# A change to a kernel

A Trainium2 kernel in Tile. Each change is traced through the code before it is run; then its result is given, and at the end why.

## The inputs

From the reference program:

~~~python
kernel_name = 'mk_adaln_ffn_d4_seqx_r4_280c99'
~~~

The reference program's inputs, by name, type and shape:

~~~text
x: float32 [32, 64, 512]
itok_B_1_198: int32 [32]
itok_B_0_7: int32 [32]
itok_B_0_6: int32 [32]
itok_Bx257_0_4111: int32 [32, 257]
itok_B_37_3939: int32 [32]
L0_cond_weights: float32 [200, 64, 64]
L0_ffn_ln1_w: float32 [512]
L0_ffn_ln2_w: float32 [512]
L0_ffn_kv_d_w: float32 [512, 128]
L0_ffn_q_d_w: float32 [512, 128]
L0_ffn_k_u_w: float32 [128, 256]
L0_ffn_v_u_w: float32 [128, 512]
L0_ffn_q_u_w: float32 [128, 256]
L0_ffn_rope_k_w: float32 [512, 256]
L0_ffn_rope_q_w: float32 [128, 256]
L0_ffn_o_w: float32 [512, 512]
L0_ffn_sh_gate: float32 [512, 256]
L0_ffn_sh_up: float32 [512, 256]
L0_ffn_sh_down: float32 [256, 512]
L0_ffn_r_gate: float32 [7, 512, 256]
L0_ffn_r_up: float32 [7, 512, 256]
L0_ffn_r_down: float32 [7, 256, 512]
L0_ffn_router_w: float32 [512, 7]
L0_ffn_router_b: float32 [7]
L1_cond_weights: float32 [8, 64, 64]
L1_ffn_gate_w: float32 [32, 512]
L1_ffn_gate_b: float32 [32]
L1_ffn_w_gate: float32 [32, 512, 256]
L1_ffn_b_gate: float32 [32, 256]
L1_ffn_w_up: float32 [32, 512, 256]
L1_ffn_b_up: float32 [32, 256]
L1_ffn_w_down: float32 [32, 256, 512]
L1_ffn_b_down: float32 [32, 512]
L2_cond_W: float32 [512, 512]
L2_cond_A: float32 [8, 16, 512]
L2_cond_Bm: float32 [8, 512, 16]
L2_cond_scalings: float32 [8]
L2_ffn_gamma: float32 [512]
L2_ffn_beta: float32 [512]
L2_ffn_mu: float32 [512, 16, 128]
L2_ffn_scale: float32 [1]
L2_ffn_W1: float32 [16, 512, 128]
L2_ffn_b1: float32 [16, 128]
L2_ffn_W2: float32 [16, 128, 512]
L2_ffn_b2: float32 [16, 512]
L3_cond_Wq: float32 [512, 512]
L3_cond_Wk: float32 [256, 512]
L3_cond_Wv: float32 [256, 512]
L3_cond_Wo: float32 [512, 512]
L3_cond_q_norm_scale: float32 [64]
L3_cond_k_norm_scale: float32 [64]
L3_cond_k_blocks: float32 [4112, 4, 16, 64]
L3_cond_v_blocks: float32 [4112, 4, 16, 64]
L3_ffn_weight: float32 [512, 512]
L3_ffn_bias: float32 [512]
~~~

## The kernel

This version passes the check below. Parts that the changes do not touch are left out, as marked.

~~~python
from contextlib import ExitStack
from functools import partial
from types import SimpleNamespace
import numpy as np
import concourse.bass as bass
import concourse.tile as tile
from concourse import mybir
F32 = mybir.dt.float32
BF16 = mybir.dt.bfloat16
F16 = mybir.dt.float16
I32 = mybir.dt.int32
U32 = mybir.dt.uint32
# ... lines 13 to 15 left out
PSUM = bass.MemoryType.PSUM
DRAM = bass.MemoryType.DRAM
P = 128
B, T, D = 32, 64, 512
NT = B * T // P
N = B * T
NEG = -1.0e30
MAGIC = 12582912.0
# ... lines 24 to 26 left out
WB = 4
# ... lines 28 to 36 left out
LEAD = 3
# ... lines 38 to 48 left out
NK = KB * BLK
CH = NK // 3
_GROUPS = ("cst", "cst01", "cst3", "cst1", "cst1s")
def _spread():
    sel, at = [], FIXED1 * 320 // P
# ... lines 54 to 119 left out
def _chunks(w):
    c = w.shape[0] // P
    return w.reshape(c, P, w.shape[1]).transpose(1, 0, 2)
def _layout(i):
    a = {}
    for k, group in _consts().items():
        a[k] = np.concatenate(list(group.values()), 1)
# ... lines 127 to 130 left out
    a["cond0"] = np.stack((c0[:, 0], c0[:, 1, ::-1]), 1).reshape(NT, 2).T
    a["cond1"] = i["itok_B_0_7"].reshape(NT, 2).T
    a["adapt"] = i["itok_B_0_6"].reshape(1, B)
    a["kvlen2"] = i["itok_B_37_3939"].reshape(NT, 2).T
    a["kvlen"] = i["itok_B_37_3939"].reshape(1, B)
    a["table"] = i["itok_Bx257_0_4111"]
    a["wc0"] = i["L0_cond_weights"].reshape(-1, 64)
    a["wc1"] = i["L1_cond_weights"].reshape(-1, 64)
    a["ln1"] = i["L0_ffn_ln1_w"].reshape(4, P).T
    a["ln2"] = i["L0_ffn_ln2_w"].reshape(4, P).T
    a["w_lat"] = np.concatenate([_chunks(i["L0_ffn_kv_d_w"]), _chunks(i["L0_ffn_q_d_w"])], 2)
# ... lines 142 to 144 left out
    a["w_kr"] = _chunks(i["L0_ffn_rope_k_w"])
    v = i["L0_ffn_v_u_w"].reshape(P, 8, 2, 32)
    a["w_v"] = v.transpose(0, 2, 1, 3).reshape(P, D)
    a["w_o"] = _chunks(i["L0_ffn_o_w"])
    a["w_sh"] = np.concatenate([_chunks(i["L0_ffn_sh_gate"]), _chunks(i["L0_ffn_sh_up"])], 2)
    a["w_shd"] = _chunks(i["L0_ffn_sh_down"])
    a["w_r0"] = _chunks(i["L0_ffn_router_w"])
    a["b_r0"] = i["L0_ffn_router_b"].reshape(1, E0)
    def experts(gate, up, down, *more):
        e = gate.shape[0]
        g = gate.reshape(e, 4, P, 256).transpose(0, 2, 1, 3).reshape(e * P, 1024)
        u = up.reshape(e, 4, P, 256).transpose(0, 2, 1, 3).reshape(e * P, 1024)
        d = down.reshape(e, 2, P, D).transpose(0, 2, 1, 3).reshape(e * P, 1024)
        more = [m.reshape(e, 2, P).transpose(0, 2, 1).reshape(e * P, 2) for m in more]
        return np.concatenate([g, u, d, *more], 1)
    a["w_e0"] = experts(i["L0_ffn_r_gate"], i["L0_ffn_r_up"], i["L0_ffn_r_down"])
    a["w_r1"] = _chunks(i["L1_ffn_gate_w"].T)
    a["b_r1"] = i["L1_ffn_gate_b"].reshape(E1, 1)
    a["w_e1"] = experts(
        i["L1_ffn_w_gate"], i["L1_ffn_w_up"], i["L1_ffn_w_down"], i["L1_ffn_b_gate"], i["L1_ffn_b_up"]
# ... lines 165 to 171 stand in the diff
    a["beta"] = i["L2_ffn_beta"].reshape(1, D)
    a["scale2"] = i["L2_ffn_scale"].reshape(1, 1)
    a["mu"] = _chunks(i["L2_ffn_mu"].reshape(D, 2048))
    a["mu_s"] = i["L2_ffn_mu"].reshape(D, 2048).T
    a["w1"] = i["L2_ffn_W1"].reshape(16, 4, P, P).transpose(2, 1, 0, 3).reshape(P, 4, 2048)
    a["b1"] = i["L2_ffn_b1"].reshape(1, 2048)
# ... lines 178 to 182 left out
    a["w_q3"] = _chunks(wq.T)
    a["w_kv3"] = _chunks(np.concatenate([i["L3_cond_Wk"], i["L3_cond_Wv"]], 0).T)
    a["w_o3"] = _chunks(i["L3_cond_Wo"].T.reshape(2, 2, 2, 64, D).transpose(0, 2, 1, 3, 4).reshape(D, D))
# ... lines 186 to 191 left out
    a["w_i8"] = _chunks(i["L3_ffn_weight"])
    a["bias3"] = i["L3_ffn_bias"].reshape(1, D)
    return {k: np.ascontiguousarray(v) for k, v in a.items()}
class Ordered:
    def __init__(self, g, engine):
        self.g, self.engine = g, engine
    def __getattr__(self, name):
        issue = getattr(self.engine, name)
        def ordered(*args, **kw):
            ins = issue(*args, **kw)
# ... lines 202 to 204 left out
class Prog:
    def __init__(self, tc, a, ctx):
        self.tc, self.nc, self.a = tc, tc.nc, a
        self.const = ctx.enter_context(tc.tile_pool(name="const", bufs=1))
        self.dram = ctx.enter_context(tc.tile_pool(name="scratch", bufs=1, space=DRAM))
# ... lines 210 to 217 left out
    def constants(self, pool, group, later=False, **kw):
        if kw:
            n = self.a[group].shape[1]
# ... lines 221 to 224 left out
        at = 0
# ... lines 226 to 228 left out
    def c(self, name):
        return self.named[name]
    def load_x(self, pool, src, i, bufs, later=False, eng=None):
# ... lines 232 to 234 left out
    def dma(self, out, in_, eng=None, later=True):
        ins = (eng or self.nc.sync).dma_start(out=out, in_=in_)
        if later:
            self.tc.keep_in_program_order(ins)
# ... lines 239 to 255 left out
    def pin(self, ins):
        self.tc.keep_in_program_order(ins)
    def first(self, at, ins):
        if at == 0:
            self.pin(ins)
    def stream(self, name):
        return self.dram.tile([N, D], F32, name=name)
# ... lines 263 to 272 left out
    def load_bcast(self, pool, name, dt=F32, parts=P, eng=None, later=False):
        n = self.a[name].shape[1]
        t = pool.tile([parts, n], dt, name=f"bc_{name}")
        self.dma(t, self.a[name][0].partition_broadcast(parts), eng, later)
        return t
# ... lines 278 to 290 left out
    def gather(self, out, src, idx, bound=None, later=False):
        kw = {} if bound is None else dict(bounds_check=bound, oob_is_err=False)
        ins = self.nc.gpsimd.indirect_dma_start(
            out=out, out_offset=None, in_=src, in_offset=bass.IndirectOffsetOnAxis(ap=idx, axis=0), **kw
        )
        if later:
            self.tc.keep_in_program_order(ins)
    def transpose4(self, ps, pool, src, name, scale=None, bufs=None, keep=None, pin=False):
        nc = self.nc
        tp = ps.tile([P, 4, P], F32, name="tp", tag="tp", **({} if bufs is None else dict(bufs=bufs)))
# ... lines 301 to 310 left out
    def power(self, pool, src, which, name, pin=False):
        out = pool.tile(list(src.shape), F32, name=name)
        ins = self.nc.gpsimd.tensor_tensor(out, src, self.c(which)[:, : src.shape[1]], ALU.pow)
# ... lines 314 to 316 left out
    def rms_scaled(self, pool, src, name, pin=False):
# ... lines 318 to 340 left out
def layer0(g, w3, pool3):
    tc, nc, a = g.tc, g.nc, g.a
    with ExitStack() as ctx:
# ... lines 344 to 348 left out
        with ExitStack() as c1:
            wp = c1.enter_context(tc.tile_pool(name="l0w", bufs=1))
# ... lines 351 to 375 left out
            bank = ps.tile([P, 512], F32, name="tok", tag="tok", bufs=1)
# ... lines 377 to 409 left out
        w3["sb"] = ctx.enter_context(tc.tile_pool(name="l3p", bufs=1))
# ... lines 411 to 414 left out
class Shared:
    def __init__(self, g):
        self.g, self.ctx = g, ExitStack()
        self.pool = self.ctx.enter_context(
            g.tc.tile_pool(name="shared", bufs=1, side="right", reuse_waits="tile")
# ... lines 420 to 422 left out
    def pieces(self, sb, ps, todo, x):
        nc, w = self.g.held, self.w
        gus, sgs, ys, acts = {}, {}, {}, {}
        def up(i, q):
# ... lines 427 to 457 left out
class Front:
    def __init__(self, g, sb, ps, w, br, ln2, at, m, x, other, xs, shared):
        self.shared = shared
        self.g, self.sb, self.ps, self.w, self.br, self.ln2 = g, sb, ps, w, br, ln2
        self.at, self.m, self.x, self.other, self.xs = at, m, x, other, xs
# ... lines 463 to 470 left out
    def turn(self, src, dst, act, scale=None):
        nc = self.g.nc
        tp = self.ps.tile([P, 4, P], F32, name="tp", tag="one")
        for c in range(4):
            self.pe.transpose(tp[:, c, :], src[:, c * P : (c + 1) * P], self.g.ident)
        if scale is not None:
            nc.vector.tensor_tensor(dst, tp, scale.unsqueeze(2).to_broadcast([P, 4, P]), ALU.mult)
        elif act:
            nc.scalar.copy(dst, tp)
        else:
            nc.vector.tensor_copy(dst, tp)
# ... lines 482 to 488 left out
        g, nc, sb = self.g, self.g.nc, self.sb
# ... lines 490 to 533 left out
        g, nc, pe, sb, w = self.g, self.g.nc, self.pe, self.sb, self.w
# ... lines 535 to 573 left out
    def scores(self, i):
        g, nc, sb = self.g, self.g.nc, self.sb
        qT, kT = self.take(i, "qT", "kT")
        s = sb.tile([P, 16, 64], F32, name="s")
        mask = g.c("causal").unsqueeze(1).to_broadcast([P, 4, 64])
        for rr in range(2):
            sp = self.ps.tile([P, 2, D], F32, name="sp", tag="big", bufs=2)
            for r2 in range(2):
                q0 = 32 * (2 * rr + r2)
                for c in range(4):
                    for b in range(2):
                        cols = slice(64 * b, 64 * b + 64)
# ... lines 586 to 629 left out
        for odd in range(2):
# ... lines 631 to 648 left out
        nc, sb = self.g.nc, self.sb
# ... lines 650 to 655 left out
    def scaled(self, i):
# ... lines 657 to 706 left out
    def up(self, i, quarters):
# ... lines 708 to 743 left out
    def tail(self):
# ... lines 745 to 775 left out
        self.scaled(c)
        self.down_rows(a)
        self.up(b, (0,))
# ... lines 779 to 781 left out
        self.up(b, (1,))
# ... lines 783 to 789 left out
        self.up(b, (2, 3))
# ... lines 791 to 793 left out
        self.up(c, (0, 1, 2))
# ... lines 795 to 797 left out
        self.up(c, (3,))
# ... lines 799 to 803 left out
def ffn(g, sb, ps, xT, wg, wu, wd, act, bias):
    nc = g.nc
    gu = ps.tile([P, 4, P], F32, name="gu", tag="mm")
    for j, wj in enumerate((wg, wu)):
        for ic in range(2):
            for c in range(4):
                nc.tensor.matmul(
                    gu[:, 2 * j + ic, :], wj[:, c, ic * P : (ic + 1) * P], xT[:, c, :], start=c == 0, stop=c == 3
# ... lines 812 to 819 left out
def l0_expert(g, sb, hT, gate, up, bias):
    nc = g.nc
    sg = sb.tile(list(gate.shape), F32, name="sg")
    nc.scalar.activation(sg, gate, AF.Sigmoid)
    nc.vector.scalar_tensor_tensor(sg, gate, 0.125, sg, ALU.mult, ALU.mult)
# ... lines 825 to 835 stand in the diff
    nc.vector.tensor_tensor(hT, up_, ga, ALU.mult)
class Moe:
    ranked = False
    def __init__(self, g, ctx, keep, E, K, caps, V, wname, wlen, act, scale, bias=None):
        self.g, self.keep, self.E, self.K, self.caps, self.V = g, keep, E, K, caps, V
        self.C = caps[0]
        self.wname, self.wlen, self.act, self.scale = wname, wlen, act, scale
        self.bias = bias
        tc = g.tc
        self.tiles = sum(caps) // P
        self.rows = g.stream(f"rows{E}")
        self.ys = g.ys[E]
        self.slot = g.const.tile([P, NT, K], I32, name=f"slot{E}")
# ... lines 849 to 855 left out
        self.stok = keep.tile([P, self.tiles], I32, name=f"stok{E}")
        self.wp = ctx.enter_context(tc.tile_pool(name=f"ew{E}", bufs=WB - 1, reuse_waits="tile"))
        self.wts, self.bds = {}, {}
# ... lines 859 to 867 left out
        ):
            at = 0
            for k, size in enumerate(sizes):
                col = 0
                while col < size:
# ... lines 873 to 876 left out
                    parts[at // P].append((k, col, row, n))
# ... lines 878 to 883 left out
    def weights(self, e, behind=False):
        if e < self.E and e not in self.wts:
            pool = self.more if e % WB == WB - 1 else self.wp
            t = pool.tile([P, self.wlen], F32, name="wt")
            if behind:
                self.g.pin(self.g.nc.vector.memset(t[0:1, 0:1], 0.0))
            self.ask_weights(t, e)
            self.wts[e] = t
# ... lines 892 to 898 stand in the diff
        self.g.dma(t, self.g.a[self.wname][e * P : (e + 1) * P, :])
    def ask_bias(self, t, e):
        self.g.dma(t, self.g.a[self.bias][e].partition_broadcast(P))
    def limit(self, sb, hot):
        return float(self.C)
    def begin(self, sb, bank, at):
        nc, iota = self.g.nc, self.g.c("iota")[:, 0 : self.E]
        self.bank, self.at = bank, at
# ... lines 907 to 909 left out
    def mark(self, sb, sl, slot, ov, i, n, tiles, bufs=1):
        nc, iota, K = self.g.nc, self.g.c("iota"), self.K
        ai = sb.tile([P, n, K], I32, name=f"ai{n}")
# ... lines 913 to 915 left out
        row = sb.tile([P, n, K], F32, name=f"row{n}")
        nc.vector.scalar_tensor_tensor(row, tl, -float(P), sl, ALU.mult, ALU.add)
# ... lines 918 to 921 left out
        for o, w, v in ((a_, tiles, tl), (b_, P, row)):
            nc.vector.tensor_tensor(
                o, iota[:, 0:w].unsqueeze(1).to_broadcast([P, n * K, w]),
                v.rearrange("p n k -> p (n k)").unsqueeze(2).to_broadcast([P, n * K, w]), ALU.is_equal,
# ... lines 926 to 938 left out
    def put(self, sb, i, n):
# ... lines 940 to 942 left out
        shape = [P, n, K, E]
        hot = sb.tile(shape, F32, name=f"hot{n}")
        nc.vector.tensor_tensor(
            hot, g.c("iota")[:, 0:E].unsqueeze(1).unsqueeze(1).to_broadcast(shape),
            fi.unsqueeze(3).to_broadcast(shape), ALU.is_equal,
# ... lines 948 to 953 left out
        at = self.at[:, 0 : n * E].rearrange("p (n e) -> p n e", n=n)
# ... lines 955 to 987 left out
    def ready(self, ctx):
        self.xp = ctx.enter_context(self.g.tc.tile_pool(name=f"ex{self.E}", bufs=8, reuse_waits="tile"))
        self.more = ctx.enter_context(self.g.tc.tile_pool(name=f"em{self.E}", bufs=1, reuse_waits="tile"))
# ... lines 991 to 1002 left out
    def beyond(self):
# ... lines 1004 to 1008 left out
        with tc.If(n > 0), ExitStack() as ctx:
# ... lines 1010 to 1024 left out
            stok = sb.tile([P, V], I32, name="vtok")
# ... lines 1026 to 1028 left out
            for i in range(NT):
                fi, place = self.chosen[:, i, :], self.place[:, i, :]
                hot = sb.tile([P, K, E], F32, name="vhot")
                nc.vector.tensor_tensor(
                    hot, iota[:, 0:E].unsqueeze(1).to_broadcast([P, K, E]),
                    fi.unsqueeze(2).to_broadcast([P, K, E]), ALU.is_equal,
# ... lines 1035 to 1043 left out
                if isinstance(cap, float):
# ... lines 1045 to 1049 left out
                ai = sb.tile([P, 1, K], I32, name="vai")
                nc.vector.tensor_copy(ai, at)
                d = sb.tile([P, K], F32, name="vd")
                nc.vector.scalar_tensor_tensor(d, a0, float(self.tiles * P), own, ALU.add, ALU.subtract)
# ... lines 1054 to 1065 left out
            eid = sb.tile([P, V], F32, name="eid")
            nc.vector.tensor_reduce(eid, past, AX.X, ALU.add)
            nc.vector.tensor_scalar(eid, eid, float(E - 1), None, ALU.min)
            if self.bias:
                each = sb.tile([P, V], I32, name="eidi")
                nc.vector.tensor_copy(each, eid)
# ... lines 1072 to 1078 stand in the diff
                xT = g.transpose4(ps, sb, xr, "vxT", self.scale)
                wg, wu, wd, bias = self.parts(wt)
                y = ffn(g, sb, ps, xT, wg, wu, wd, self.act, bias)
                yo = sb.tile([P, D], F32, name="vyo", bufs=2)
                if self.bias:
                    bd = sb.tile([P, D], F32, name="vbd", bufs=1)
                    g.gather(bd, g.a[self.bias], each[:, t : t + 1])
                    nc.vector.tensor_tensor(yo, y, bd, ALU.add)
                else:
                    g.evac(yo, y)
                r = (self.tiles + t) * P
                nc.sync.dma_start(out=self.ys[r : r + P, :], in_=yo)
    def starts(self, start):
        self.g.nc.vector.tensor_scalar(start, start, float(P), -float(self.C), ALU.mult, ALU.add)
    def parts(self, wt):
        return (
            wt[:, 0:1024].rearrange("p (c f) -> p c f", c=4), wt[:, 1024:2048].rearrange("p (c f) -> p c f", c=4),
            wt[:, 2048:3072].rearrange("p (c f) -> p c f", c=2), wt[:, 3072:] if self.wlen > 3072 else None,
        )
    def run(self, xs, per_tile):
# ... lines 1099 to 1104 left out
        with ExitStack() as ctx:
# ... lines 1106 to 1116 left out
            def turn(t):
                tp = ps.tile([P, 4, P], F32, name="tp", tag="tp")
                for c in range(4):
                    follow(nc.tensor.transpose(tp[:, c, :], xrs[t][:, c * P : (c + 1) * P], g.ident))
                for u, col, row, n in self.of_unit[t]:
                    if u not in xTs:
                        xTs[u] = sb.tile([P, 4, most], F32, name="xT", bufs=3)
                    out, src = xTs[u][:, :, col : col + n], tp[:, :, row : row + n]
                    if self.scale is None:
                        g.evac(out, src)
                    else:
                        nc.vector.tensor_tensor(
                            out, src, self.scale.unsqueeze(2).to_broadcast([P, 4, n]), ALU.mult
                        )
            def into(u, ic):
# ... lines 1132 to 1144 left out
                kw = dict(bias=None) if bias is None else dict(bias=bias[:, ic::2], bufs=2)
                self.act(g, sb, hTs[e][:, ic, at : at + n], *gu, **kw)
            def out_of(t):
# ... lines 1148 to 1155 left out
                yo = sb.tile([P, D], F32, name="yo", bufs=4)
                if self.bias:
                    for e, _, row, n in self.of_expert[t]:
                        r = slice(row, row + n)
                        nc.vector.tensor_tensor(yo[r], y[r], self.bds[e][r], ALU.add)
                else:
                    g.evac(yo, y)
                nc.sync.dma_start(out=self.ys[t * P : (t + 1) * P, :], in_=yo)
# ... lines 1164 to 1167 left out
            while turned < tiles_to(0):
                turn(turned)
# ... lines 1170 to 1172 left out
            for u in range(len(self.units)):
# ... lines 1174 to 1180 left out
                for ic in range(2):
                    for _ in into(u, ic):
                        if turned < tiles_to(u + 1):
                            turn(turned)
# ... lines 1185 to 1196 left out
                        self.weights(FIXED1)
            while done < self.tiles:
                out_of(done)
                done += 1
            if isinstance(per_tile, Side):
                per_tile.finish()
# ... lines 1203 to 1210 stand in the diff
        def fetch(pool, i, bufs):
# ... lines 1212 to 1225 stand in the diff
        return combined
class Ranked(Moe):
    ranked = True
    def begin(self, sb, ps):
        nc, g = self.g.nc, self.g
        nc.vector.memset(self.pre[:, 0], 0.0)
        self.iota = sb.tile([P, P, K1], F16, name="iota16", bufs=1)
        nc.vector.tensor_copy(self.iota, g.c("iota").unsqueeze(2).to_broadcast([P, P, K1]))
        self.table = ps.tile([TC1, P], F32, name="table", bufs=1)
        self.tok = self.keep.tile([TC1, P], F32, name="tokens1")
        self.room = self.keep.tile([P, 2, E1], F32, name="room1")
        self.widx = self.keep.tile([P, E1], I32, name="widx1")
        self.each = self.keep.tile([P, E1], I32, name="each1")
        self.fixed = self.keep.tile([P, FIXED1 * 320 // P], I32, name="fixed1")
# ... lines 1240 to 1246 left out
    def put(self, sb, ps, i, n, at):
# ... lines 1248 to 1250 left out
        new = lambda name, shape, dt, bufs: sb.tile([P, 4] + shape, dt, name=name, bufs=bufs)[:, 0:n]
# ... lines 1252 to 1254 left out
        shape = [P, n, E, K]
        nc.vector.tensor_tensor(
            hot, self.iota[:, 0:E].unsqueeze(1).to_broadcast(shape), fh.unsqueeze(2).to_broadcast(shape), ALU.is_equal
# ... lines 1258 to 1264 left out
        before = ps.tile([P, 4, E], F32, name="at", bufs=1)[:, 0:n]
# ... lines 1266 to 1270 left out
        nc.vector.tensor_tensor(
            rank.rearrange("p n k e -> p n e k"), hot, before.unsqueeze(3).to_broadcast(shape), ALU.mult
# ... lines 1273 to 1277 left out
        row = new("row", [K], F16, 2)
# ... lines 1279 to 1284 left out
        for o, w, v in ((a_, TC1, tl), (b_, P, row)):
            to = [P, n, w, K]
# ... lines 1287 to 1299 left out
    def softmax(self):
        nc, gates, vals = self.g.held, self.gates, self.vals
        shape = [P, NT, K1]
# ... lines 1303 to 1313 left out
        for o, cols, which in (
            (fixed[:, 0:2], slice(0, P), slice(0, 64, 32)), (fixed[0:64, 2:3], slice(0, 64), slice(64, 65)),
            (fixed[64:P, 2:5], slice(0, 64), slice(1, 96, 32)), (fixed[0:64, 3:5], slice(64, P), slice(1, 64, 32)),
        ):
            nc.tensor.matmul(o, tok[:, cols], ident[0:TC1, which], start=True, stop=True)
        nc.vector.tensor_copy(self.fixed, fixed)
    def rank(self, sb, ps, follow):
# ... lines 1321 to 1323 left out
        work = sb.tile([P, D], F32, name="yo", bufs=4)
# ... lines 1325 to 1327 left out
        bank = ps.tile([P, D], F32, name="y", tag="y")
        tot, nth, room = bank[:, 0:32], bank[:, 32:64], bank[:, 64:128]
        n = self.tiles - FIXED1 * 320 // P
        lists, table = bank[0:TC1, 128:256], bank[:, 256 : 256 + n]
# ... lines 1332 to 1353 left out
        for k, ((to, row, rows), j) in enumerate(todo):
# ... lines 1355 to 1365 left out
    def slots(self, sb, i, n):
        nc, K, E = self.g.nc, self.K, self.E
        shape = [P, n * K, E]
# ... lines 1369 to 1375 left out
        at = sb.tile([P, n * K], F32, name="slotf", bufs=1)
# ... lines 1377 to 1397 left out
class Bridge:
    def __init__(self, g, xs, shared):
        self.g, self.xs, self.shared, self.ctx = g, xs, shared, ExitStack()
        self.pool = self.ctx.enter_context(
            g.tc.tile_pool(name="bridge", bufs=1, side="right", reuse_waits="tile")
# ... lines 1403 to 1430 left out
class Mixed:
    def __init__(self, g, sb, ps, wp, m, before, bridge, wr, br, xs):
        self.g, self.sb, self.ps, self.wp, self.m, self.before = g, sb, ps, wp, m, before
        self.bridge, self.wr, self.br, self.xs = bridge, wr, br, xs
        self.yk, self.c, self.cT, self.parts, self.rp = {}, {}, {}, {}, {}
        self.late = []
    def fetch(self, s):
# ... lines 1438 to 1440 left out
        self.yk[s] = [self.sb.tile([P, D], F32, name="yk", bufs=K0 * (LEAD + 1)) for _ in range(K0)]
        for k, yk in enumerate(self.yk[s]):
# ... lines 1443 to 1448 left out
        for k, yk in enumerate(self.yk.pop(s)):
# ... lines 1450 to 1461 left out
    def turn(self, s):
        nc, c = self.g.held, self.c.pop(s)
        tp = self.ps.tile([P, 4, P], F32, name="tp", bufs=1)
        for cc in range(4):
            nc.tensor.transpose(tp[:, cc, :], c[:, cc * P : (cc + 1) * P], self.g.ident)
        self.cT[s] = self.sb.tile([P, 4, P], F32, name="cT", bufs=2)
        nc.scalar.copy(self.cT[s], tp)
# ... lines 1469 to 1480 left out
    def run(self):
# ... lines 1482 to 1544 left out
        for engine in ("tensor", "vector", "scalar", "vector", "scalar"):
# ... lines 1546 to 1550 left out
        assert not puts and not pieces and not self.late, puts
        m.end(self.ps)
        next(gates, None)
def layer1(g, bridge, combined, beside, w2):
    tc, nc, a = g.tc, g.nc, g.a
    with ExitStack() as ctx:
# ... lines 1557 to 1560 left out
        with ExitStack() as c1:
            wp = c1.enter_context(tc.tile_pool(name="l1w", bufs=1, reuse_waits="tile"))
            sb = c1.enter_context(tc.tile_pool(name="l1sb", bufs=3, reuse_waits="tile"))
            ps = c1.enter_context(tc.tile_pool(name="l1ps", bufs=2, space=PSUM, reuse_waits="tile"))
            wr = g.load(wp, "w_r1")
            br = wp.tile([P, 1], F32, name="br1")
            nc.vector.memset(br, 0.0)
            g.dma(br[0:E1, :], a["b_r1"])
            m.begin(sb, ps)
            Mixed(g, sb, ps, wp, m, combined.moe, bridge, wr, br, xs).run()
            bridge.close()
        for k in ("first", "pool"):
# ... lines 1573 to 1576 left out
                m.slots(sb, i - 3, 4)
            if i >= NT:
                w2["sb"], w2["ps"] = sb, ps
                next(beside, None)
        combined = m.run(xs, ahead)
        m.beyond()
# ... lines 1583 to 1602 stand in the diff
    sp = w["ps"].tile([P, 1], F32, name="sp2", tag="y")
# ... lines 1604 to 1611 stand in the diff
        if e >= 2:
            m = mus.pop(e - 2)
            nc.scalar.activation(m, m, AF.Square, accum_out=cs[:, e - 2 : e - 1])
        if e < 16:
            mus[e] = sb.tile([P, D], F32, name="mus", bufs=2)
# ... lines 1617 to 1628 stand in the diff
        pool = lambda name, bufs, **kw: ctx.enter_context(
            tc.tile_pool(name=name, bufs=bufs, reuse_waits="tile", **kw)
        )
        wp = pool("l2w", 1)
        sb = pool("l2sb", 1)
        s2 = pool("l2s2", 2)
        ps = pool("l2ps", 2, space=PSUM)
        xs, xb = g.stream("x2"), g.stream("x2b")
        x = [combined(sb, 0, 4)]
        lora = Lora(g, w, sb, s2, ps, x[0], 0)
        lora.turn()
        for k in ("gamma", "beta"):
# ... lines 1641 to 1647 stand in the diff
        norm = l2_norm_pieces(g, w, sb, s2, yp, nc.vector)
        lora = Lora(g, w, sb, s2, ps, x[1], 1)
# ... lines 1650 to 1656 stand in the diff
        for k in ("w2", "b2"):
            w[k] = g.load(wp, k, nc.scalar, True)
        w["bias3"] = g.load_bcast(wp, "bias3", eng=nc.scalar, later=True)
        xnT, nn = g.transpose4(ps, s2, xn[0], "xnT2"), xn[1]
        xn = l2_norm(g, w, sb, s2, yp)
        last = None
        rows = cache_rows(g, sb, w3)
        for i in range(NT + 1):
            soft = Softmaxes(g, w, sb, s2, ps, xnT) if i < NT else None
            mix = Mix(g, w, sb, s2, ps, x[i - 1], *last) if last else None
# ... lines 1667 to 1670 left out
            if len(x) < NT:
                t, adds = combined.fetch(sb, i + 2, 4)
                x.append(t)
            if mix and not soft:
                mix.turn(0)
                mix.turn(1)
            if soft:
                for q in range(4):
                    soft.logits(q)
                    if mix and q < 2:
                        mix.turn(q)
# ... lines 1682 to 1686 left out
            if i == 0:
                z = Mix(g, w, sb, s2, ps, None, None, None, xnT, nn, None)
            else:
                z = mix if mix.z is None else None
            early = soft and mix and not z
            lora = Lora(g, w, sb, s2, ps, x[i + 1], i + 1) if mix and i + 1 < NT else None
# ... lines 1693 to 1699 stand in the diff
                norm = l2_norm_pieces(g, w, sb, s2, lora.product())
                next(norm)
                mix.total()
                soft.over_slots()
                mix.turn(2)
            else:
# ... lines 1706 to 1723 left out
                    soft.over_slots()
                if z:
                    z.hidden(3)
                    next(rows, None)
            if mix and not early:
                if lora:
# ... lines 1730 to 1745 stand in the diff
            if mix:
                mix.dispatch(1)
                mix.combine(0)
                if lora:
                    next(norm)
                add(0)
                mix.bias()
                mix.turn(3)
# ... lines 1754 to 1761 left out
                if lora:
# ... lines 1763 to 1769 left out
            if i + 1 < NT:
                xnT, nn = g.transpose4(ps, s2, xn[0], "xnT2", pin=True), xn[1]
# ... lines 1772 to 1778 left out
def cache_rows(g, sb, w3):
    w3["rows"] = g.dram.tile([B, 3, CH, D], F32, name="oldkv")
    for b in range(B):
        for c in range(3):
            t = sb.tile([CH, D], F32, name="kvst", bufs=1)
            g.gather(t, g.a["kv"], w3["gidx"][0:CH, c * B + b : c * B + b + 1], later=True)
            g.dma(w3["rows"][b, c], t)
            yield
class Lora:
    def __init__(self, g, w, sb, s2, ps, x, i):
        self.g, self.w, self.sb, self.s2, self.ps, self.x, self.i = g, w, sb, s2, ps, x, i
    def turn(self):
        g, nc = self.g, self.g.nc
        tp = self.ps.tile([P, 4, P], F32, name="tp", tag="tp")
        for c in range(4):
# ... lines 1794 to 1821 stand in the diff
def l2_norm_pieces(g, w, sb, s2, yp, eng=None):
    nc = g.nc
    st = s2.tile([P, 6], F32, name="st")
    g.pin(nc.vector.bn_stats(st, yp))
    mv = s2.tile([P, 2], F32, name="mv")
    nc.vector.bn_aggr(mv, st)
    ve = s2.tile([P, 1], F32, name="ve")
    g.pin(nc.vector.tensor_scalar(ve, mv[:, 1:2], 1e-5, None, ALU.add))
    rs = g.power(s2, ve, "nhalf", "rs")
    yield
    xl = sb.tile([P, D], F32, name="xl")
    g.pin(nc.vector.tensor_scalar(xl, yp, mv[:, 0:1], rs, ALU.subtract, ALU.mult))
    for k, op in (("gamma", ALU.mult), ("beta", ALU.add)):
        ins = (eng or nc.gpsimd).tensor_tensor(xl, xl, w[k], op)
# ... lines 1836 to 1838 left out
    ss = s2.tile([P, 1], F32, name="ss2")
    nc.scalar.activation(sq, xl, AF.Square, accum_out=ss)
    nn = g.power(s2, ss, "half", "nn")
    yield
    g.pin(nc.vector.tensor_scalar(nn, nn, 1e-12, None, ALU.max))
    rn = s2.tile([P, 1], F32, name="rn")
    nc.vector.reciprocal(rn, nn)
    g.pin(nc.vector.tensor_scalar(xl, xl, rn, None, ALU.mult))
    yield xl, nn
class Softmaxes:
    def __init__(self, g, w, sb, s2, ps, xnT):
        self.g, self.w, self.sb, self.s2, self.ps, self.xnT = g, w, sb, s2, ps, xnT
        self.lT, self.eT = [], []
    def logits(self, q):
        g, nc, w = self.g, self.g.nc, self.w
        lp = self.ps.tile([P, 4, P], F32, name="lp2", tag="mm")
        for e in range(4):
            for c in range(4):
                g.first(e + c, nc.tensor.matmul(
                    lp[:, e, :], w["mu"][:, c, (4 * q + e) * P : (4 * q + e + 1) * P], self.xnT[:, c, :],
                    start=c == 0, stop=c == 3,
                ))
        lT = self.s2.tile([P, 4, P], F32, name="lT", bufs=8)
# ... lines 1862 to 1864 left out
        self.lT.append(lT)
# ... lines 1866 to 1893 left out
        tp = self.ps.tile([P, P], F32, name="tp2", tag="tp")
# ... lines 1895 to 1902 left out
        g.pin(nc.tensor.matmul(bp, g.ones, self.dg, start=True, stop=True))
# ... lines 1904 to 1906 left out
class Mix:
    def __init__(self, g, w, sb, s2, ps, x, eT, lT, xnT, nn, z):
        self.g, self.w, self.sb, self.s2, self.ps, self.x = g, w, sb, s2, ps, x
        self.eT, self.lT, self.xnT, self.nn, self.z = eT, lT, xnT, nn, z
        self.ews, self.hs, self.gTs, self.out = {}, {}, {}, None
    def hidden(self, q):
        g, nc, w = self.g, self.g.nc, self.w
        self.z = self.z or []
        cols = slice(q * D, (q + 1) * D)
        zp = self.ps.tile([P, D], F32, name="zp", tag="mm")
        for c in range(4):
            g.first(c, nc.tensor.matmul(zp, self.xnT[:, c, :], w["w1"][:, c, cols], start=c == 0, stop=c == 3))
# ... lines 1919 to 1921 left out
    def turn(self, q):
        g, nc = self.g, self.g.nc
        ep = self.ps.tile([P, 4, P], F32, name="ep", tag="tp")
        for e in range(4):
            g.first(e, nc.tensor.transpose(ep[:, e, :], self.eT[q][:, e, :], g.ident))
        self.ews[q] = self.s2.tile([P, 4, P], F32, name="ew")
        g.pin(nc.scalar.copy(self.ews[q], ep))
# ... lines 1929 to 1957 left out
    def combine(self, q):
        g, nc = self.g, self.g.nc
        gp = self.ps.tile([P, 4, P], F32, name="gp2", tag="gp", bufs=1)
        for e in range(4):
            for b in range(2):
                cols = slice(64 * b, 64 * b + 64)
# ... lines 1964 to 1988 left out
def layer3_ahead(g, pool, w):
# ... lines 1990 to 1997 left out
    sb = w["sb"]
    ps = w["ps"]
# ... lines 2000 to 2006 left out
    wt = g.load(sb, "w_i8", later=True)
# ... lines 2008 to 2055 left out
    row = sb.tile([P, 3 * B], F32, name="rowf")
# ... lines 2057 to 2064 left out
    wp = ps.tile([P, B * 5], F32, name="wblk", tag="tp")
# ... lines 2066 to 2078 left out
    later = []
    for at, n in ((0, P), (P, B * 5 - P)):
        tp = ps.tile([P, 2, P], F32, name="wrT", tag="tp")
# ... lines 2082 to 2089 left out
        same = sb.tile([n, B * 5], F32, name=f"same{at}")
# ... lines 2091 to 2096 left out
    lp = ps.tile([P, B * 5], F32, name="later", tag="tp")
    for k, (ok, same) in enumerate(later):
        nc.tensor.matmul(lp, ok, same, start=k == 0, stop=k == 1)
# ... lines 2100 to 2112 left out
    sc = sb.tile([P, 4], F32, name="wsc")
    nc.vector.tensor_reduce(sc, wt, AX.X, ALU.max, apply_absolute_value=True)
# ... lines 2115 to 2125 left out
        tp = ps.tile([P, 4, P], BF16, name="wtp", tag="tp")
# ... lines 2127 to 2140 left out
    sb = w["sb"]
# ... lines 2142 to 2161 left out
LATE = 5
LAST = 3
def layer3(g, w, xs, xb):
    tc, nc, a = g.tc, g.nc, g.a
    new = g.dram.tile([N, D], F32, name="newkv")
    with ExitStack() as ctx:
        pool = lambda name, bufs, **kw: ctx.enter_context(
            tc.tile_pool(name=name, bufs=bufs, reuse_waits="tile", **kw)
        )
        wp = pool("l3w", 1)
# ... lines 2172 to 2182 left out
        cols = wp.tile(list(w["oidx"].shape), I32, name="oidxs")
# ... lines 2184 to 2198 left out
        with ExitStack() as c1:
            xp = c1.enter_context(tc.tile_pool(name="l3x", bufs=4, reuse_waits="tile"))
            for part in (slice(0, 4), slice(4, NT)):
                g.dma(tab[1][:, part], w["tab"][:, 1, part])
                fetch(2 if part.start == 0 else 3)
# ... lines 2204 to 2209 left out
            xT, held, turned = {}, [], {}
            def turn(i):
                if i < NT - LAST:
                    xT[i] = g.transpose4(ps, sb, x[i], "xT3", bufs=3, keep=LAG + 3, pin=True)
                elif i < NT:
                    tp = ps.tile([P, 4, P], F32, name="tp", tag="tp", bufs=3)
                    for c in range(4):
                        g.first(c, nc.tensor.transpose(tp[:, c, :], x[i][:, c * P : (c + 1) * P], g.ident))
                    j = 4 * (i - NT + LAST)
                    xT[i] = tab[1][:, j : j + 4, :]
                    g.evac(xT[i], tp)
                fetch(i + 4)
            def heads(ps, i, q):
                tp = ps.tile([P, 4, P], F32, name="tp", tag="tp", bufs=3)
# ... lines 2224 to 2230 left out
            turn(0)
            outs = []
            for u in range(len(units) + 5):
                if u == 1:
                    g.dma(wq, a["w_q3"])
                    g.dma(tab[0], w["tab"][:, 0])
                elif u == 12:
                    w["w_o3"] = g.load(wp, "w_o3", later=True)
                    w["jt"] = g.load(wp, "jt", later=True)
                    for k in ("wqT", "wsb"):
                        t = wp.tile(list(w[k].shape), w[k].dtype, name=f"{k}3")
                        g.dma(t, w[k])
                        w[k] = t
                if u < len(units):
                    z, i = units[u]
                    if z:
                        turn(i + 1)
                    pp = ps.tile([P, D], F32, name="pp3", tag="pp", bufs=5)
                    for c in range(4):
                        nc.tensor.matmul(
# ... lines 2251 to 2257 stand in the diff
                        slow.append((i, out))
                        held.append(None)
                    elif z:
                        nc.scalar.copy(out[:, 256:512], pp[:, 256:512])
                        held.append((pp, out, l3_length(g, sb, pp[:, 0:256])))
                    else:
                        held.append((pp, out, l3_length(g, sb, pp)))
# ... lines 2265 to 2283 left out
            g.pin(nc.gpsimd.tensor_copy(cols, w["oidx"]))
            new_rows(0)
            new_rows(1)
        sb = pool("l3sb", 2)
        ps = pool("l3ps", 3, space=PSUM)
# ... lines 2289 to 2300 left out
        def project(i):
            pp = ps.tile([P, D], F32, name="pp3", tag="y3" if i % 2 else "acc", bufs=1)
            for c in range(4):
                g.first(c, nc.tensor.matmul(pp, xT[i][:, c, :], wq[:, c, :], start=c == 0, stop=c == 3))
            out = wp.tile([P, D], F32, name=f"qlate{i}")
# ... lines 2306 to 2331 left out
def l3_length(g, sb, src, late=False):
# ... lines 2333 to 2344 left out
def l3_rotate(g, sb, out, src, r, tab, alone=False):
# ... lines 2346 to 2366 left out
class Attend:
    def __init__(self, g, w, sb, ps, kvs, qT, xb):
        self.g, self.w, self.sb, self.ps, self.kvs, self.qT, self.xb = g, w, sb, ps, kvs, qT, xb
# ... lines 2370 to 2386 left out
    def mask(self, b):
# ... lines 2388 to 2390 left out
        mask = self.sb.tile([P, NK], F32, name="mask3", bufs=4)
# ... lines 2392 to 2394 left out
        nc, sb = self.g.nc, self.sb
# ... lines 2396 to 2417 left out
    def turn(self, s, j):
        nc = self.g.nc
        pp = self.ps.tile([CH, 3, P], F32, name="pT", tag="tp", bufs=3)
        for c in range(3):
            nc.tensor.transpose(pp[:, c, :], self.s[s][j][:, c * CH : (c + 1) * CH], self.g.ident)
        pT = self.sb.tile([CH, 3, P], F32, name="pTs", bufs=6)
        if j == 0:
            nc.scalar.copy(pT, pp)
        else:
            nc.vector.tensor_copy(pT, pp)
        self.pT.setdefault(s, []).append(pT)
# ... lines 2429 to 2455 left out
    def product(self, i, c):
        g, nc, sb, w = self.g, self.g.nc, self.sb, self.w
        if c == 0:
            self.yp = self.ps.tile([P, D], F32, name="y3", tag="y3", bufs=1)
            self.xt = g.load_x(sb, self.xb, i, 3)
        yp, x = self.yp, self.xt
        nc.tensor.matmul(yp, self.oT[i][:, c // 2, c % 2, :], w["w_o3"][:, c, :], start=c == 0, stop=c == 3)
        if c < 3:
            return
        sc = sb.tile([P, 1], F32, name="xsc")
        nc.vector.tensor_reduce(sc, yp, AX.X, ALU.max, apply_absolute_value=True)
        nc.vector.tensor_scalar(sc, sc, 1.0 / 127.0, 1e-12, ALU.mult, ALU.max)
        ri = sb.tile([P, 1], F32, name="xri")
        nc.vector.reciprocal(ri, sc)
        y = sb.tile([P, D], F32, name="y3s", bufs=1)
        yq = sb.tile([P, D], BF16, name="yq")
        round_int8(nc, y, yq, yp, ri)
        def turn():
            tp = self.ps.tile([P, 4, P], BF16, name="qtp", tag="tp", bufs=3)
            for c in range(4):
                nc.tensor.transpose(tp[:, c, :], yq[:, c * P : (c + 1) * P], w["idb"])
            self.yT = sb.tile([P, 4, P], BF16, name="yT")
            nc.scalar.copy(self.yT, tp)
        def finish():
            acc = self.ps.tile([P, D], F32, name="acc3", tag="acc", bufs=1)
            for c in range(4):
                nc.tensor.matmul(acc, self.yT[:, c, :], w["wqT"][:, c, :], start=c == 0, stop=c == 3)
            o = sb.tile([P, D], F32, name="out3")
            nc.vector.scalar_tensor_tensor(o, acc, sc, w["wsb"], ALU.mult, ALU.mult)
            nc.vector.tensor_tensor(o, o, x, ALU.add)
            nc.sync.dma_start(out=g.a["out"][i * P : (i + 1) * P, :], in_=o)
        self.rest += [lambda: None, turn, finish]
def program(tc, a):
    with ExitStack() as ctx:
        g = Prog(tc, a, ctx)
        w3 = {}
        pool3 = ctx.enter_context(tc.tile_pool(name="w3", bufs=1))
        bridge, combined = layer0(g, w3, pool3)
        with ExitStack() as within:
            pool = lambda name, ctx: partial(
                ctx.enter_context, tc.tile_pool(name=name, bufs=1, side="right", reuse_waits="tile")
# ... lines 2497 to 2518 left out
~~~

## The check

Each version is built for the chip and then run in the instruction-level simulator with its race detector on. The run must end, and the outputs must be finite and agree with the reference within bounds. A version can fail by a data race, a semaphore race, a deadlock, NaN or inf, wrong values, a read of memory that it has not written, or a refusal by the build. The simulator fills memory that was never written with NaN and refuses most reads of bytes that still belong to an earlier tile. Tile gives a tile its slot at its first write; tiles of one tag take their slots in the order in which the code first writes them, while other ready work may be reordered; a deadlock over slots is found when the kernel is built. The race detector takes semaphore waits and drains, with what follows from them, as order. Queue order serves between TensorE's matmuls and transposes, except in the row-tile case below; on another engine it does not order a compute instruction's write after an earlier compute instruction's read, whatever the distance. It also counts as data races, when nothing orders them, two engines on one PSUM bank and 32-partition quadrant, reads included; two matmuls from different row tiles of one tiling mode into one bank and quadrant; and two Pool instructions in which different Q7 cores both read or both write the same 16 partitions, the cores being counted from each operand's start partition. A wait on an engine's compute instruction covers its earlier compute instructions. Most reads of SBUF or PSUM bytes last written under another tensor's name are refused, padding included.

## Change 1, to the kernel above

~~~diff
--- before.py
+++ after.py
@@ -165,7 +165,7 @@
     )
     a["b_d1"] = i["L1_ffn_b_down"]
     a["w_2"] = _chunks(i["L2_cond_W"].T)
-    a["w_a"] = _chunks(i["L2_cond_A"].reshape(P, D).T)
+    a["w_a"] = i["L2_cond_A"].reshape(P, D)
     a["w_b"] = i["L2_cond_Bm"].transpose(0, 2, 1).reshape(P, D)
     a["scal"] = i["L2_cond_scalings"].reshape(8, 1)
     a["gamma"] = i["L2_ffn_gamma"].reshape(1, D)
@@ -825,11 +825,11 @@
     nc.vector.tensor_tensor(hT, up, sg, ALU.mult)
 def l1_expert(g, sb, hT, gate, up, bias, **kw):
     nc = g.nc
-    ga = sb.tile([P, gate.shape[1]], F32, name="ga")
+    ga = sb.tile([P, gate.shape[1]], F32, name="ga", bufs=2)
     nc.vector.tensor_scalar(ga, gate, bias[:, 0:1], 7.0, ALU.add, ALU.min)
     sg = sb.tile([P, gate.shape[1]], F32, name="sg", **kw)
     nc.scalar.activation(sg, ga, AF.Sigmoid, scale=1.702)
-    up_ = sb.tile([P, gate.shape[1]], F32, name="up")
+    up_ = sb.tile([P, gate.shape[1]], F32, name="up", bufs=2)
     nc.vector.tensor_scalar(up_, up, bias[:, 1:2], 7.0, ALU.add, ALU.min)
     nc.vector.tensor_scalar(up_, up_, -7.0, 1.0, ALU.max, ALU.add)
     g.pin(nc.gpsimd.tensor_tensor(ga, ga, sg, ALU.mult))
@@ -892,7 +892,7 @@
         return self.wts.get(e)
     def bias_of(self, e):
         if self.bias and e < self.E and e not in self.bds:
-            self.bds[e] = self.xp.tile([P, D], F32, name="bd", bufs=4)
+            self.bds[e] = self.xp.tile([P, D], F32, name="bd", bufs=3)
             self.ask_bias(self.bds[e], e)
         return self.bds.get(e)
     def ask_weights(self, t, e):
@@ -1072,7 +1072,7 @@
             widx = sb.tile([P, V], I32, name="widx")
             nc.vector.tensor_scalar(widx, eid, float(P), g.c("p"), ALU.mult, ALU.add)
             for t in range(V):
-                wt = sb.tile([P, self.wlen], F32, name="vwt", bufs=2)
+                wt = sb.tile([P, self.wlen], F32, name="vwt", bufs=1)
                 g.gather(wt, g.a[self.wname], widx[:, t : t + 1])
                 xr = sb.tile([P, D], F32, name="vxr", bufs=1)
                 g.gather(xr, self.rows, stok[:, t : t + 1])
@@ -1203,8 +1203,7 @@
         def combined(pool, i, bufs):
             x = g.load_x(pool, xs, i, bufs)
             for k in range(K):
-                kw = dict(name="yk", bufs=3) if k < 3 else dict(name="xl")
-                yk = pool.tile([P, D], F32, **kw)
+                yk = pool.tile([P, D], F32, name=f"z{k}")
                 g.gather(yk, self.ys, self.slot[:, i, k : k + 1], later=True)
                 g.pin(nc.vector.scalar_tensor_tensor(x, yk, self.gates[:, i, k : k + 1], x, ALU.mult, ALU.add))
             return x
@@ -1212,14 +1211,15 @@
             x = g.load_x(pool, xs, i, bufs, i < 4, nc.gpsimd if i < 4 else None)
             adds = []
             def rows(k):
-                yk = pool.tile([P, D], F32, name="yk", bufs=3)
+                kw = dict(name="z0") if i == 1 and k == 2 else dict(name="yk", bufs=2)
+                yk = pool.tile([P, D], F32, **kw)
                 g.gather(yk, self.ys, self.slot[:, i, k : k + 1], later=True)
                 adds.append(partial(add, yk, k))
             def add(yk, k):
                 g.pin(nc.vector.scalar_tensor_tensor(x, yk, self.gates[:, i, k : k + 1], x, ALU.mult, ALU.add))
                 if len(adds) < K:
                     rows(len(adds))
-            for k in range(3):
+            for k in range(3 if i == 1 else 2):
                 rows(k)
             return x, adds
         combined.fetch, combined.moe = fetch, self
@@ -1583,20 +1583,25 @@
         return combined
 def layer2_ahead(g, w):
     nc, a, first, pool = g.nc, g.a, w["first"], w["pool"]
-    names = ("w_2", "w_a", "w_b", "mu", "w1")
-    for k in names:
-        w[k] = (pool if k in ("mu", "w1") else first).tile(list(a[k].shape), F32, name=f"sb_{k}", tag=f"sb_{k}")
-    w["mask"] = pool.tile([P, B], F32, name="mask2")
+    w_2 = first.tile([P, 4, D], F32, name="sb_w_2", tag="lora0")
+    both = first.tile([P, 4, D], F32, name="sb_w_ab", tag="lora1")
+    w_a, w_b, scaled = both[:, 0], both[:, 1], [both[:, 2 + v] for v in range(2)]
+    for out, k in ((w_a, "w_a"), (w_b, "w_b"), (w_2, "w_2")):
+        g.dma(out, a[k])
+        yield
+    for k in ("mu", "w1"):
+        w[k] = pool.tile(list(a[k].shape), F32, name=f"sb_{k}", tag=f"sb_{k}")
     w["cmu"] = cmu = pool.tile([P, 16], F32, name="cmu")
-    for k in names:
-        for c in range(4 if k in ("mu", "w1") else 1):
-            part = slice(None) if k not in ("mu", "w1") else (slice(None), slice(c, c + 1))
-            g.dma(w[k][part], a[k][part])
+    w["lora"] = table = g.dram.tile([8 * P, 4 * D], F32, name="lora")
+    w["lidx"] = lidx = pool.tile([P, B], I32, name="lidx")
+    for k in ("mu", "w1"):
+        for c in range(4):
+            g.dma(w[k][:, c : c + 1], a[k][:, c : c + 1])
             yield
     sb = w["sb"]
     scale = g.load_bcast(pool, "scale2")
-    ad = g.load_bcast(pool, "adapt", I32)
-    adf = pool.tile([P, B], F32, name="adf")
+    ad = g.load_bcast(sb, "adapt", I32)
+    adf = sb.tile([P, B], F32, name="adf")
     s8 = g.load(pool, "scal")
     yield
     g.pin(nc.vector.tensor_copy(adf, ad))
@@ -1604,8 +1609,24 @@
     nc.tensor.matmul(sp, g.c("sel8")[0:8, :], s8, start=True, stop=True)
     sc = pool.tile([P, 1], F32, name="sc2")
     nc.vector.tensor_copy(sc, sp)
-    nc.vector.tensor_scalar(w["mask"], adf, g.c("pd16"), sc, ALU.is_equal, ALU.mult)
+    nc.vector.tensor_scalar(lidx, adf, float(P), g.c("p"), ALU.mult, ALU.add)
+    odd = pool.tile([P, 2], F32, name="odd2")
+    nc.vector.tensor_scalar(odd[:, 0:1], g.c("pd16"), 0.5, 0.25, ALU.mult, ALU.subtract)
+    nc.vector.tensor_scalar(odd[:, 0:1], odd[:, 0:1], MAGIC, MAGIC, ALU.add, ALU.subtract)
+    nc.vector.scalar_tensor_tensor(odd[:, 1:2], odd[:, 0:1], -2.0, g.c("pd16"), ALU.mult, ALU.add)
+    nc.vector.tensor_scalar(odd[:, 0:1], odd[:, 1:2], -1.0, 1.0, ALU.mult, ALU.add)
+    for v in range(2):
+        nc.vector.tensor_scalar(scaled[v], w_a, odd[:, v : v + 1], sc, ALU.mult, ALU.mult)
     yield
+    def folded(c, v, k):
+        for j in (2 * k, 2 * k + 1):
+            bank = w["ps"].tile([P, D], F32, name="fold", tag=("tp", "y")[j % 2])
+            r = slice(32 * j, 32 * j + 32)
+            g.first(j % 2, nc.tensor.matmul(bank, scaled[v][r, c * P : (c + 1) * P], w_b[r, :], start=True, stop=True))
+            o = sb.tile([P, D], F32, name="fold", tag="yo", bufs=4)
+            nc.vector.tensor_tensor(o, bank, w_2[:, c, :], ALU.add)
+            e = 2 * j + v
+            g.dma(table[e * P : (e + 1) * P, c * D : (c + 1) * D], o)
     cs = pool.tile([P, 16], F32, name="cs2")
     mus = {}
     for e in range(18):
@@ -1617,12 +1638,21 @@
             g.dma(mus[e], a["mu_s"][e * P : (e + 1) * P, :])
         yield
         if e < 16:
+            folded(e // 4, e // 2 % 2, e % 2)
             yield
+    w["folded"] = folded_rows(g, w, 0)
     cn = g.power(pool, cs, "half", "cn")
     yield
     nc.vector.tensor_scalar(cn, cn, 1e-12, None, ALU.max)
     nc.vector.reciprocal(cmu, cn)
     nc.vector.tensor_scalar(cmu, cmu, scale, None, ALU.mult)
+def folded_rows(g, w, i):
+    out = []
+    for h in range(2):
+        t = w["first"].tile([P, 4, D], F32, name=f"w_l{h}", tag=f"lora{h}")
+        g.gather(t.rearrange("p c d -> p (c d)"), w["lora"], w["lidx"][:, 2 * i + h : 2 * i + h + 1], later=True)
+        out.append(t)
+    return out
 def layer2(g, w, combined, first, w3):
     tc, nc, a = g.tc, g.nc, g.a
     with ExitStack() as ctx:
@@ -1641,7 +1671,6 @@
             w[k] = g.load_bcast(wp, k, eng=nc.scalar, later=True)
         t, adds = combined.fetch(sb, 1, 4)
         x.append(t)
-        lora.adapter()
         yp = lora.product()
         for k in range(K1):
             adds[k]()
@@ -1650,7 +1679,6 @@
         lora.turn()
         next(norm)
         next(norm)
-        lora.adapter()
         xn = next(norm)
         yp = lora.product()
         w["b1"] = g.load_bcast(wp, "b1", eng=nc.scalar, later=True)
@@ -1693,7 +1721,6 @@
             if early:
                 lora.turn()
                 mix.sums()
-                lora.adapter()
                 soft.highest()
                 soft.divide(3)
                 mix.dispatch(0)
@@ -1730,16 +1757,15 @@
                     lora.turn()
                 mix.sums()
                 mix.dispatch(0)
-                if lora:
-                    lora.adapter()
                 mix.turn(2)
                 if lora:
                     norm = l2_norm_pieces(g, w, sb, s2, lora.product())
                     next(norm)
                     if i + 2 == NT:
-                        w3["w_kv3"] = first.tile([P, 4, D], F32, name="w_kv3", tag="sb_w_2")
+                        w3["w_kv3"] = first.tile([P, 4, D], F32, name="w_kv3", tag="lora0")
                         g.dma(w3["w_kv3"], a["w_kv3"])
-                        w3["x3"] = [first.tile([P, D], F32, name="x3", tag=f"sb_{k}") for k in ("w_a", "w_b")]
+                        x3 = first.tile([P, 4, D], F32, name="x3", tag="lora1")
+                        w3["x3"], w3["late"] = ([x3[:, j] for j in (k, k + 1)] for k in (0, 2))
                         for j in range(2):
                             g.dma(w3["x3"][j], xs[j * P : (j + 1) * P, :])
                 mix.total()
@@ -1794,28 +1820,18 @@
             g.first(c, nc.tensor.transpose(tp[:, c, :], self.x[:, c * P : (c + 1) * P], g.ident))
         self.xT = self.sb.tile([P, 4, P], F32, name="fT")
         nc.scalar.copy(self.xT, tp)
-    def adapter(self):
+    def product(self):
         g, nc, w, i = self.g, self.g.nc, self.w, self.i
-        ap = self.ps.tile([P, 2, T], F32, name="ap2", tag="tp")
-        for c in range(4):
-            g.first(c, nc.tensor.matmul(
-                ap.rearrange("p b t -> p (b t)"), w["w_a"][:, c, :], self.xT[:, c, :], start=c == 0, stop=c == 3
-            ))
-        self.am = self.s2.tile([P, 2, T], F32, name="am")
-        g.pin(nc.vector.tensor_tensor(
-            self.am, ap, w["mask"][:, 2 * i : 2 * i + 2].unsqueeze(2).to_broadcast([P, 2, T]), ALU.mult
-        ))
-    def product(self):
-        g, nc, w = self.g, self.g.nc, self.w
         yp = self.ps.tile([P, D], F32, name="yp", tag="mm")
         for c in range(4):
-            g.first(c, nc.tensor.matmul(yp, self.xT[:, c, :], w["w_2"][:, c, :], start=c == 0, stop=False))
-        nc.tensor.matmul(yp, self.am.rearrange("p b t -> p (b t)"), w["w_b"], start=False, stop=True)
+            for h in range(2):
+                r = slice(64 * h, 64 * h + 64)
+                g.first(c + h, nc.tensor.matmul(
+                    yp[r, :], self.xT[:, c, r], w["folded"][h][:, c, :], start=c == 0, stop=c == 3
+                ))
+        if i + 1 < NT:
+            w["folded"] = folded_rows(g, w, i + 1)
         return yp
-    def run(self):
-        self.turn()
-        self.adapter()
-        return self.product()
 def l2_norm(g, w, sb, s2, yp):
     *_, out = l2_norm_pieces(g, w, sb, s2, yp)
     return out
@@ -2251,7 +2267,7 @@
                             pp, xT[i][:, c, :], (w["w_kv3"] if z else wq)[:, c, :], start=c == 0, stop=c == 3
                         )
                     late = not z and i >= NT - LATE
-                    out = wp.tile([P, D], F32, name=f"qlate{i}") if late else sb.tile([P, D], F32, name="qkv3", bufs=6)
+                    out = w["late"][i - NT + LATE] if late else sb.tile([P, D], F32, name="qkv3", bufs=6)
                     outs.append(out)
                     if late:
                         nc.scalar.copy(out, pp)
~~~

### Trace

1. The hunks in order.
- a: `w_a` in DRAM becomes [128, 512].
- b: `ga` and `up` get `bufs=2`.
- c: `bd` goes from 4 slots to 3.
- d: `vwt` goes from 2 slots to 1.
- e: `combined` uses tags `z0` to `z{K-1}`.
- f: `fetch` uses `yk` with 2 slots, tag `z0` for i=1, k=2, and prefetches 3 or 2 rows.
- g: `layer2_ahead` allocates `w_2` (tag `lora0`) and `both` (tag `lora1`), the DRAM `table` [1024, 2048] and `lidx`. `ad` and `adf` move to `sb`.
- h: `odd`, `scaled[v]` and `folded` are added, with PSUM tags `tp` and `y` and SBUF tag `yo`.
- i: `folded` is called for each e < 16, and `folded_rows` is added.
- j: three `lora.adapter()` calls go. `w_kv3` takes `lora0`, and `x3` takes `lora1` with `late` as its slices 2 and 3.
- k: `product` runs eight matmuls into halves of `yp` and then prefetches.
- l: in `layer3`, `out = w["late"][i - NT + LATE]`.

2. Hunk l is the tightest index. `w3["late"]` is built by `([x3[:, j] for j in (k, k + 1)] for k in (0, 2))`, so it is the list `[x3[:, 2], x3[:, 3]]` of length 2. The condition is `late = not z and i >= NT - LATE`, with `NT = 32*64//128 = 16` and `LATE = 5`, so it holds from i = 11. The index is i − 11. Does a query unit with i ≥ 13 reach this line? It would give index 2 and an IndexError while tracing. The lines that build `units` are left out. The printed code has `LAST = 3` and a separate `project(i)` after the loop that multiplies by `wq` and allocates its own `qlate{i}`. In `turn`, `i < NT - LAST` takes the ordinary transpose, and tiles 13 to 15 park `xT` in `tab[1]`. Tags must not carry two meanings, so `project` serves other i than the loop. That fits queries 13 to 15 going through `project` and the loop seeing late i = 11 and 12 only, indices 0 and 1. The printed lines show no overrun.

3. `x3` is first written by the DMAs into slices 0 and 1. Slices 2 and 3 are written by `nc.scalar.copy(out, pp)` under the name `x3` before `slow` reads them. The pool `first` also holds `w_kv3` and `x3`, which `layer3` reads. Its close relative to the use of `slow` is left out.

4. The fold indices. Row p of `w_a` and `w_b` is adapter p//16, rank p%16, and `pd16` was compared with the adapter id, so it is p//16. For pd16 = 0, 1, 2, 7, the value `0.5*pd16 - 0.25` is −0.25, 0.25, 0.75, 3.25, which MAGIC rounds to 0, 0, 1, 3. Then `odd[:,1] = pd16 - 2*floor` is the parity and `odd[:,0]` is one minus it. Partitions 32j to 32j+31 hold adapters 2j and 2j+1, and `scaled[v]` keeps 2j+v, which matches `e = 2 * j + v`. The matmul gives bank[din, dout] = the sum over rank of s·A[r, cP+din]·B[r, dout], added to `w_2[:, c, :]`. The calls run e=0: (0,0,0), j=0,1; e=7: (1,1,1), j=2,3; e=15: (3,1,1). All 4×2×4 = 32 blocks of `table` are written once, so the gather meets no NaN.

5. The row-tile matmuls in `folded` start at partitions 0, 32, 64 and 96, with both operands at the same start. The Trainium skill, "TensorE: Matmul & The Clock Gate", allows these four positions when they match the operands. Can two row tiles hit one bank? Even j uses tag `tp` and odd j uses tag `y`, so neighbours are distinct live tiles. Tag `tp` sees j = 0, 2, 0, 2, which are different row tiles. Reuse of a slot waits for the release of the earlier `fold`, which follows the VectorE `tensor_tensor(o, bank, ...)`, which in turn waits on the earlier matmul. That semaphore chain orders them. The add has one PSUM input and one SBUF input, which is legal.

6. `lidx` is `adf*128 + p`, at most 7·128+127 = 1023, inside the 1024 rows. Column 2i+h is batch 2i+h, whose tokens are partitions 64h to 64h+63 of tile i. The gathers read `table` after its DMAs through Tile's tracking of the DRAM tile.

7. PSUM in `product`. The order is c=0 h=0 start, c=0 h=1 start, then accumulation. Does the second start clear the first group's bits? The Trainium skill, "PSUM — Partial Sum Buffer", limits the clear to the quadrants written. h=0 writes quadrants 0 and 1, and h=1 writes 2 and 3, so the groups are independent. Both contract over 128 rows, so they are column tiles and queue order serves.

8. Slots of `lora0` and `lora1`, assuming one slot each. The chain for `lora0` is `w_2`, `w_l0` for i = 0 to 15, then `w_kv3`. `w_2` is last read by the final fold add, which is written before `folded_rows(g, w, 0)`. Each `folded_rows(i + 1)` is written after the matmuls that read the tiles for i. `product` for i = 15 occurs at loop i = 14, where `i + 2 == NT`. It fetches nothing more, and `w_kv3` and `x3` follow it. The matmuls, fold adds and `table` DMAs that the pinned gathers on Pool wait for are earlier in program order, so no cycle shows.

9. Tag `yk` with 2 slots. For i ≥ 2, rows 0 and 1 are gathered, `add(0)` frees a slot and then allocates row 2, and `add(1)` does the same for row 3. Each allocation follows the add that frees it. For i = 1, `z0` was last read by the k=0 add of `combined`, written earlier. After `adds[0]`, row 3 takes a freed `yk`. `Mix.hidden` probably uses the `z` tags later, on lines left out.

10. Hunks b to d. `ga` and `up` are consumed inside each `l1_expert` call. `vwt` is read by `ffn` before the next gather. Whether three `bd` slots suffice depends on where `bias_of` is called against `out_of`, which is left out. `yo` tiles from `folded` are written and stored within the call.

11. Space. `first` grows from 8+2+2 KiB to 16 KiB per partition, 4 KiB more. Against it, `bd` saves 2 KiB, `yk` saves 2 KiB, `ga` and `up` shrink, and two `qlate` tiles of 2 KiB go. The total cannot be formed.

12. No fault is certain on the printed lines. The open risks, in order, are the length of `late`, SBUF space, and `bd` slots. The riskiest new access is the row-tile matmul into `bank`, closed by `tag=("tp", "y")[j % 2]` and the VectorE read between reuses. The forecast is a pass.

Verdict before the run: it passes the check (chance of passing: 60 in 100).

### Result

The version passed the check.

## Why change 1 passed

A near version failed with a data race:

~~~text
PsumBankConflict: PSUM bank conflict (core 0): PE WRITE(fold_9969) and the earlier PE WRITE(fold_9969) both use PSUM bank 3, partitions 0-31, and nothing orders them: the earlier instruction is PE instruction #3585 and engine PE is only synchronized with PE instructions through #3578. PSUM collision: two Tensor Engine matmuls from different row tiles (stationary operands at SBUF partitions 0 and 32, tiling mode 32x128) write the same PSUM bank quadrant (partitions 0-127 and 0-127) without ordering. The PE array runs different row tiles of one tiling mode concurrently; on trn2 this is NRT error 1004 (PSUM_COLLISION) at 4 or more fp32 columns per matmul and silently wrong sums at 1-2 columns.
[cut]
~~~

From that version to this one:

~~~diff
--- before.py
+++ after.py
@@ -1619,17 +1619,13 @@
         nc.vector.tensor_scalar(scaled[v], w_a, odd[:, v : v + 1], sc, ALU.mult, ALU.mult)
     yield
-    to = table.rearrange("(j v p) (c d) -> v p j c d", j=4, v=2, c=4)
-    def folded(c, n):
-        cols = slice(n * P, (n + 1) * P)
-        for v in range(2):
-            bank = w["ps"].tile([P, 4, P], F32, name="fold", tag=("y", "tp")[v])
-            for j in range(4):
-                r = slice(32 * j, 32 * j + 32)
-                g.first(v + j, nc.tensor.matmul(
-                    bank[:, j, :], scaled[v][r, c * P : (c + 1) * P], w_b[r, cols], start=True, stop=True
-                ))
-            o = sb.tile([P, 4, P], F32, name="folds", tag="mus", bufs=2)
-            nc.vector.tensor_tensor(o, bank, w_2[:, c, cols].unsqueeze(1).to_broadcast([P, 4, P]), ALU.add)
-            g.dma(to[v][:, :, c, cols], o)
+    def folded(c, v, k):
+        for j in (2 * k, 2 * k + 1):
+            bank = w["ps"].tile([P, D], F32, name="fold", tag=("tp", "y")[j % 2])
+            r = slice(32 * j, 32 * j + 32)
+            g.first(j % 2, nc.tensor.matmul(bank, scaled[v][r, c * P : (c + 1) * P], w_b[r, :], start=True, stop=True))
+            o = sb.tile([P, D], F32, name="fold", tag="yo", bufs=4)
+            nc.vector.tensor_tensor(o, bank, w_2[:, c, :], ALU.add)
+            e = 2 * j + v
+            g.dma(table[e * P : (e + 1) * P, c * D : (c + 1) * D], o)
     cs = pool.tile([P, 16], F32, name="cs2")
     mus = {}
@@ -1643,5 +1639,5 @@
         yield
         if e < 16:
-            folded(e // 4, e % 4)
+            folded(e // 4, e // 2 % 2, e % 2)
             yield
     w["folded"] = folded_rows(g, w, 0)
~~~

The riskiest place is `folded`, whose matmuls take 32-row operands `scaled[v][r, ...]` and `w_b[r, :]` at start partition 32j, so each j is a different row tile. The rule comes from the message and agrees with the Trainium skill, "PSUM — Partial Sum Buffer": matmuls from different row tiles of one tiling mode must not write one bank and quadrant unless a wait or an explicit drain orders them, and queue order on TensorE is not enough.

The near version allocated one `bank` of shape [P, 4, P], which is 512 fp32 or one bank, outside `for j in range(4)`, and wrote `bank[:, j, :]` four times with nothing between. The message names that pair: two writes of `fold_9969` to bank 3, with stationary operands at partitions 0 and 32, which are j = 0 and j = 1. Disjoint columns did not separate them, and at 128 columns a matmul the message gives error 1004 on trn2.

This version allocates `bank = w["ps"].tile([P, D], F32, name="fold", ...)` inside the loop over j, so each matmul owns a tile and a bank. A slot is reused only after `nc.vector.tensor_tensor(o, bank, w_2[:, c, :], ALU.add)` has read it, and that read waits on the earlier matmul. The chip is not run.

The trace in hindsight. Step 5 decided it, though the closing line is the allocation of `bank` inside the loop over j; the near version also alternated `("y", "tp")` and still raced.

Step 1 miscounts hunk j: the diff removes four `lora.adapter()` calls from `layer2`, not three. The rule in step 2 that a tag must not carry two meanings is false, since this version puts `w_2`, `w_l0` and `w_kv3` on the one tag `lora0` and passes. Neither error bears on the result.

Step 2 guessed the left-out `units`, partly on that rule; the successful build shows the index into `late` stayed within 0 and 1. Step 8 assumed one slot for `lora0` and `lora1`. Steps 3, 9 and 10 rested on left-out lines, and step 11 formed no total. The result settles, for the build and the simulator, the life of `first`, the three `bd` slots, the two `yk` slots and the space.

To carry over. Where a change adds matmuls whose operands start at different 32-partition offsets, check that the outputs of different row tiles of one tiling mode go to different PSUM banks or quadrants, or that a wait or an explicit drain orders them, since different columns of one bank do not separate them. Then check that a reused slot waits on the read of the earlier result.
